# Layer 0 self rows: computed on chip through a transpose and a projection instead of reloaded from table0, with shared storage for the sums and probabilities

A Trainium2 kernel in raw Bass, reviewed for correctness before it was run.

## The reference

~~~python
import numpy as np
import jax
import jax.numpy as jnp
def _softmax(x, axis=-1):
    return jax.nn.softmax(x, axis=axis)
def _gelu(x):
    return jax.nn.gelu(x, approximate=True)
def _silu(x):
    return jax.nn.silu(x)
def _sigmoid(x):
    return jax.nn.sigmoid(x)
def _layernorm(x, axis=-1, eps=1e-05):
    m = jnp.mean(x, axis=axis, keepdims=True)
    v = jnp.var(x, axis=axis, keepdims=True)
    return (x - m) / jnp.sqrt(v + eps)
def _scatter_add(tgt, idx, src, axis=0):
    return tgt.at[idx].add(src)
def _segment_sum(src, seg, n):
    return jax.ops.segment_sum(src, seg, n)
kernel_name = 'mk_adj_preln_d2_adj_r2_6a01e2'
def setup_inputs(seed: int=0):
    np.random.seed(seed)
    _w = jnp.asarray
    def _rec_inputs():
        import jax
        import jax.numpy as jnp
        _gk = jax.random.key(seed)
        x = -0.0005207 + 1.001 * jax.random.normal(jax.random.fold_in(_gk, 1), (8192, 128), jnp.float32)
        _a = jax.random.bernoulli(jax.random.fold_in(_gk, 2), 0.000488281, (8192, 8192))
        _a = jnp.logical_or(_a, jnp.swapaxes(_a, -1, -2))
        _a = jnp.logical_or(_a, jnp.eye(8192, dtype=bool))
        adj = _a.astype(jnp.int32)
        return (x, adj)
    x, adj = _rec_inputs()
    def _L0_gnn_setup():
        import jax, jax.numpy as jnp
        import numpy as np
        ALPHA = 0.2
        NEG_INF = -9000000000000000.0
        key = jax.random.key(seed)
        k1, k2, k3, k4 = jax.random.split(key, 4)
        N, F_in, F_out = (4096, 128, 128)
        x = jax.random.normal(k1, (N, F_in), dtype=jnp.float32)
        adj = jax.random.randint(k2, (N, N), 0, 2, dtype=jnp.int32)
        W = jax.random.normal(k3, (F_in, F_out), dtype=jnp.float32) * (1.0 / np.sqrt(F_in))
        a = jax.random.normal(k4, (2 * F_out, 1), dtype=jnp.float32) * 0.05
        return {'x': x, 'adj': adj, 'W': W, 'a': a}
    _L0_gnn_all = _L0_gnn_setup()
    _L0_gnn_in = {k: v for k, v in _L0_gnn_all.items() if k in ('W', 'a')}
    del _L0_gnn_all
    def _L1_gnn_setup():
        import math
        import jax, jax.numpy as jnp
        import numpy as np
        N = 4096
        F_IN = 128
        F_OUT = 128
        key = jax.random.key(seed)
        ks = jax.random.split(key, 9)
        s = 1.0 / math.sqrt(F_IN)
        return {'x': jax.random.normal(ks[0], (N, F_IN), dtype=jnp.float32), 'adj': jax.random.randint(ks[1], (N, N), 0, 2, dtype=jnp.int32), 'Wq': jax.random.uniform(ks[2], (F_OUT, F_IN), jnp.float32, -s, s), 'bq': jax.random.uniform(ks[3], (F_OUT,), jnp.float32, -s, s), 'Wk': jax.random.uniform(ks[4], (F_OUT, F_IN), jnp.float32, -s, s), 'bk': jax.random.uniform(ks[5], (F_OUT,), jnp.float32, -s, s), 'Wv': jax.random.uniform(ks[6], (F_OUT, F_IN), jnp.float32, -s, s), 'bv': jax.random.uniform(ks[7], (F_OUT,), jnp.float32, -s, s)}
    _L1_gnn_all = _L1_gnn_setup()
    _L1_gnn_in = {k: v for k, v in _L1_gnn_all.items() if k in ('Wq', 'bq', 'Wk', 'bk', 'Wv', 'bv')}
    del _L1_gnn_all
    return {'x': x, 'adj': adj, 'L0_gnn_W': _L0_gnn_in['W'], 'L0_gnn_a': _L0_gnn_in['a'], 'L1_gnn_Wq': _L1_gnn_in['Wq'], 'L1_gnn_bq': _L1_gnn_in['bq'], 'L1_gnn_Wk': _L1_gnn_in['Wk'], 'L1_gnn_bk': _L1_gnn_in['bk'], 'L1_gnn_Wv': _L1_gnn_in['Wv'], 'L1_gnn_bv': _L1_gnn_in['bv']}
def reference(x, adj, L0_gnn_W, L0_gnn_a, L1_gnn_Wq, L1_gnn_bq, L1_gnn_Wk, L1_gnn_bk, L1_gnn_Wv, L1_gnn_bv):
    import jax
    import jax.numpy as jnp
    def _L0_gnn_ref(x, adj, W, a):
        import jax, jax.numpy as jnp
        import numpy as np
        ALPHA = 0.2
        NEG_INF = -9000000000000000.0
        h = x @ W
        F_out = h.shape[1]
        a1 = a[:F_out, 0]
        a2 = a[F_out:, 0]
        s1 = h @ a1
        s2 = h @ a2
        e = jax.nn.leaky_relu(s1[:, None] + s2[None, :], negative_slope=ALPHA)
        scores = jnp.where(adj > 0, e, NEG_INF)
        attention = jax.nn.softmax(scores, axis=1)
        h_prime = attention @ h
        return jax.nn.elu(h_prime)
    def _L1_gnn_ref(x, adj, Wq, bq, Wk, bk, Wv, bv):
        import math
        import jax, jax.numpy as jnp
        import numpy as np
        N = 4096
        F_IN = 128
        F_OUT = 128
        q = x @ Wq.T + bq
        k = x @ Wk.T + bk
        v = x @ Wv.T + bv
        d = q.shape[-1]
        scores = q @ k.T / jnp.sqrt(jnp.asarray(d, q.dtype))
        neg = jnp.asarray(-9000000000000000.0, scores.dtype)
        scores = jnp.where(adj > 0, scores, neg)
        attention = jax.nn.softmax(scores, axis=-1)
        att = attention @ v
        return jax.nn.elu(att)
    h = jnp.maximum(_layernorm(x, axis=-1), 0.0)
    x = x + _L0_gnn_ref(h, adj, L0_gnn_W, L0_gnn_a)
    h = jnp.maximum(_layernorm(x, axis=-1), 0.0)
    x = x + _L1_gnn_ref(h, adj, L1_gnn_Wq, L1_gnn_bq, L1_gnn_Wk, L1_gnn_bk, L1_gnn_Wv, L1_gnn_bv)
    return x
_drawn_inputs = setup_inputs
def setup_inputs(seed=0):
    import zlib
    import numpy as np
    out = dict(_drawn_inputs(seed))
    spreads = {}
    factors = {'L1_gnn_Wq': 4.857, 'L1_gnn_bq': 8.0, 'L1_gnn_Wk': 4.468, 'L1_gnn_bk': 8.0}
    for name, (base, spread) in spreads.items():
        noise = np.random.default_rng([zlib.crc32(name.encode()), seed]).standard_normal(out[name].shape)
        drawn = base * np.exp(spread * noise) if base else spread * noise
        out[name] = jnp.asarray(drawn.astype(out[name].dtype))
    for name, factor in factors.items():
        out[name] = (out[name] * factor).astype(out[name].dtype)
    return out
~~~

## The kernel before

This version passed the check below.

Parts that the change does not touch are left out, as marked.

~~~python
from contextlib import ExitStack
import concourse.bass as bass
from concourse import mybir
P = 128
F32 = mybir.dt.float32
F16 = mybir.dt.float16
BF16 = mybir.dt.bfloat16
I32 = mybir.dt.int32
U32 = mybir.dt.uint32
U16 = mybir.dt.uint16
ALU = mybir.AluOpType
ACT = mybir.ActivationFunctionType
AX = mybir.AxisListType
NEG = -9000000000000000.0
ALPHA = 0.2
EPS = 1e-05
SEGS = 16
PLACE = 64
PARTS = 8
WORDS = 8 * PARTS
DEPTH = 3
ROUND = 1.5 * 2 ** 29
SLOTS = 24
REGULAR = 6
OVER = SLOTS - REGULAR
OWN = 1 + REGULAR
CHUNKS = 3
ROWS = OWN + CHUNKS
QCOLS = CHUNKS * 128
GROUP = 4
QUARTERS = 4
WIDTH = 132
LISTED = 129
DEALT = 155
def two_layer_graph_attention(nc, x, adj, W, a, Wq, bq, Wk, bk, Wv, bv, out):
    N, D = x.shape
    assert D == P and N == SEGS * 512
    T = N // P
    G = T // GROUP
    SCALE = float(D) ** -0.5
    DE = D + 1
    QUARTER = N // QUARTERS
# ... lines 43 to 45 left out
    table0 = nc.dram_tensor("table0", [N + 1, WIDTH], F32, kind="Internal").ap()
    table1 = nc.dram_tensor("table1", [N + 1, D], F32, kind="Internal").ap()
    with ExitStack() as ctx:
        ARENA = 53000
        arena = ctx.enter_context(nc.sbuf_tensor("arena", [P, ARENA], F32))
        psum = ctx.enter_context(nc.psum_tensor("psum", [P, 8, 512], F32))
        sem = lambda name: ctx.enter_context(nc.semaphore(name))
# ... lines 53 to 70 left out
        X = place([T, D])
# ... lines 72 to 78 left out
        obias = place([2, D])
        eps = place([1])
        bad = place([3])
        bad_row = place([1])
        flag = place([1], I32)
        common = top[0]
        diag = place([T], I32)
        neg_diag = place([T])
        self_s1 = place([T, 2])
        sum_all = place([T, QUARTERS])
        count_all = place([T])
        end_all = place([T])
        mid_all = place([T])
        len_all = place([T])
        idx_all = place([T, ROWS - 1], U32)
        slot_all = place([T, CHUNKS])
        pad_all = place([T, 1 + SLOTS], BF16)
        iota_q = place([CHUNKS])
        iota_over = place([OVER])
        iota_odd = place([QCOLS], F16)
        mine = place([GROUP, QCOLS])
        dist = place([2, QCOLS], F16)
        hot = place([GROUP, CHUNKS, OVER])
        idx_now = place([GROUP, ROWS - 1], U32)
        owned_list = place([GROUP, CHUNKS, DEALT])
        owned = owned_list[:, :, :, 0:P]
        early = top[0]
        Gt = place([GROUP, ROWS, WIDTH])
        weighted = place([CHUNKS, P])
        acc_sb = place([2, WIDTH])
        l10 = place([2, ROWS])
        slot_e = place([2, CHUNKS, OVER])
        S = place([2, 1 + SLOTS])
        neg_max = place([2, 1])
        gap = place([2, CHUNKS])
        p10 = place([2, ROWS])
        rinv = place([2, 1])
        pos = place([2, D])
        zexp = place([2, D])
        y = place([2, D])
        layers = top[0]
        top[0] = early
        weights = place([4, D])
        w_sb, wq_sb, wk_sb, wv_sb = (weights[:, n, :] for n in range(4))
        wk_bk = place([DE])
        cols = place([4])
        a1_c, a2_c, bq_c, bk_c = (cols[:, n:n + 1] for n in range(4))
        wT = place([2, D])
        spread = place([2, D])
        stats0 = place([T, 6])
        half_gap = place([T])
        mean = place([T])
        var = place([T])
        sd = place([T])
        rstd = place([T])
        shift = place([T])
        h_rows = place([2, 2, D])
        hT = place([2, 2 * P])
        wh_rows = place([4, 2, WIDTH])
        assert top[0] <= early + (GROUP * ROWS - 1) * WIDTH
        zeros = Gt[0:1, GROUP - 1, ROWS - 1, :]
        top[0] = layers
        ident16 = place([P], BF16)
        adj_sb = place([2, QUARTERS, QUARTER], I32)
        mask = place([2, N], BF16)
# ... lines 144 to 206 left out
        wzexp = place([D])
        wzpos = place([D])
        bank = lambda n: psum[:, n, :]
        V = [bank(0), bank(1)]
        deal_ps = [bank(2 + k)[:, 0:CHUNKS * DEALT].rearrange("p (c k) -> p c k", c=CHUNKS) for k in range(2)]
        acc_ps = [bank(4), bank(5)]
        by_slot_ps = [bank(6)[:, 32 * k:32 * k + OVER] for k in range(2)]
        max_ps = [bank(6)[:, 64 + 8 * k:64 + 8 * k + CHUNKS] for k in range(2)]
        ends_ps = bank(7)[:, 0:2]
        bad_ps = bank(7)[0:1, 104:105]
        own_ps = [bank(k)[:, 0:CHUNKS * P].rearrange("p (c q) -> p c q", c=CHUNKS) for k in range(2)]
        uq_ps = [bank(2 + k)[:, 0:CHUNKS * DE].rearrange("p (c d) -> p c d", c=CHUNKS) for k in range(2)]
        h_col_ps = bank(7)[:, 0:P]
        u_ps = bank(7)[:, 128:128 + DE]
        accT_ps = [bank(4 + k)[:, 256:256 + P] for k in range(2)]
        o_ps = [bank(4 + k)[:, 384:384 + D] for k in range(2)]
        consts_in = sem("consts_in")
        x_in = [sem(f"x_in{k}") for k in range(4)]
        diag_in = sem("diag_in")
# ... lines 226 to 260 left out
        pick_done = sem("pick_done")
        idx_done = sem("idx_done")
        idx_kept = sem("idx_kept")
        owned_done = sem("owned_done")
        bad_done = sem("bad_done")
        bad_summed = sem("bad_summed")
        flag_done = sem("flag_done")
        rows_in = [sem(f"rows_in{k}") for k in range(GROUP)]
        self_in = [sem(f"self_in{k}") for k in range(GROUP)]
        e_done = sem("e_done")
        score_done = sem("score_done")
        slot_e_done = sem("slot_e_done")
        scattered = sem("scattered")
        s_done = sem("s_done")
        max_done = sem("max_done")
        max_spread = sem("max_spread")
        gap_done = sem("gap_done")
        p_done = sem("p_done")
        weighted_done = sem("weighted_done")
# ... lines 280 to 343 left out
        w_x_done = sem("w_x_done")
        WCH = 512
        WCHUNKS = N // WCH
        PER_QUARTER = max(QUARTER // WCH, 1)
        WTILES = WCH // P
        wpsS = [bank(0), bank(1)]
        wpsT = [bank(2), bank(3)]
        block = ctx.enter_context(nc.Block())
        PICK, LATE, DONE = 3, 6, 7
        PAIRS = T // 2
        UNITS = T // 2
        def live(t, lag):
            return not isinstance(t, int) or 0 <= t - lag < T
        def at_least(eng, what, n):
            if not isinstance(n, int) or n > 0:
                eng.wait_ge(what, n)
        def unrolled(body, end):
            for g in range(end):
                body(g)
# ... lines 363 to 380 left out
        def _(sp):
# ... lines 382 to 385 left out
                  .then_inc(adj_in[k][q], 16)
            for n, w in enumerate((W, Wq, Wk, Wv)):
                sp.dma_start(weights[:, n, :], w).then_inc(consts_in, 16)
            for n, v in enumerate((a[0:D, :], a[D:2 * D, :], col(bq), col(bk))):
                sp.dma_start(cols[:, n:n + 1], v).then_inc(consts_in, 16)
            sp.dma_start(bvrow[0:1, :], bv.rearrange("(o d) -> o d", o=1)).then_inc(consts_in, 16)
            for n in range(2):
                for q in range(QUARTERS):
                    load_adj(n, n, q)
            def load_self(v, k):
                sp.dma_start(Gt[:, k, 0, :], table0[bass.ds(v * P + 1, P), :]).then_inc(self_in[k], 16)
            def load_group(g):
                for b in range(GROUP):
                    s = g * GROUP + b
                    if live(s, -2):
                        for q in range(QUARTERS):
                            sp.wait_ge(mask_done, QUARTERS * s + q + 1)
                            load_adj(s + 2, b % 2, q)
                    if isinstance(s, int) and s == 5:
                        sp.wait_ge(zeros_in, 32)
                        for k in range(4):
                            sp.wait_ge(table0_in[k], 16 * UNITS // 4)
                        load_self(0, 0)
                    if not isinstance(s, int) or 5 <= s < T + 4:
                        at_least(sp, summed, s - 7)
                        load_self(s - 4, b)
                    if b == 2 and (not isinstance(g, int) or 0 <= g - 3 < G):
                        sp.wait_ge(stage_done, (g - 2) * GROUP)
                        sp.dma_start(table1[1:N + 1, :].rearrange("(t p) d -> p t d", p=P)
                                     [:, bass.ds((g - 3) * GROUP, GROUP), :], stage[:, :, :]).then_inc(table1_in, 16)
            bodies(sp, load_group, 4, 15, 19)
            sp.wait_ge(flag_done, 1)
            whole = sp.value_load(flag[0:1, 0:1], min_val=0, max_val=1)
            with sp.If(whole > 0):
                sp.wait_ge(x_done, T)
# ... lines 421 to 436 left out
            with sp.Else():
# ... lines 438 to 442 left out
                def own_rows(g):
                    for b in range(GROUP):
                        t = g * GROUP + b
                        sp.wait_ge(summed, T + t - 3)
                        sp.dma_start(Gt[:, b, 0, 0:D], table1[bass.ds(t * P + 1, P), :]).then_inc(self_in[b], 16)
                    if not isinstance(g, int) or g >= 2:
                        write_out(g - 2)
# ... lines 450 to 454 left out
        def _(pool):
            small = dict(channel_multiplier=0, allow_small_or_imprecise_dtypes=True)
            scratch_u, scratch_p, scratch_q = hT[:, 0, 0:P], h_rows.rearrange("p a b d -> p (a b d)"), mine[:, 0, :]
            nc.gpsimd.memset(ones[:, :], 1.0).then_inc(pool_consts, 1)
            pool.wait_ge(pool_consts, 1)
            nc.gpsimd.affine_select(out=ident[:, :], in_=ones[:, 0:P], compare_op=ALU.is_equal, fill=0.0, base=0,
# ... lines 461 to 468 left out
            nc.gpsimd.memset(wh_rows[:, :, :, :], 1.0).then_inc(pool_consts, 1)
            nc.gpsimd.memset(Gt[:, GROUP - 1, ROWS - 1, :], 0.0).then_inc(pool_consts, 1)
            nc.gpsimd.iota(iota_over[:, :], pattern=[[1, OVER]], base=0, **small).then_inc(pool_consts, 1)
            nc.gpsimd.iota(part_c[:, :], pattern=[[PLACE, PARTS], [0, 8]], base=0, **small).then_inc(pool_consts, 1)
# ... lines 473 to 520 left out
        def _(dve):
# ... lines 522 to 539 left out
            DVE_CONSTS = 9 + SEGS
# ... lines 541 to 605 left out
            DECODE = 11
# ... lines 607 to 672 left out
            def split(tile, r, pair):
# ... lines 674 to 676 left out
                nc.vector.scalar_tensor_tensor(out=mid_all[:, at], in0=ends_ps, scalar=-2.0, in1=over16[:, :],
                                               op0=ALU.mult, op1=ALU.add).then_inc(split_done, 1)
                nc.vector.tensor_scalar(end_all[:, at], ends_ps, 1.0, None, ALU.mult).then_inc(split_done, 1)
            def mark(v, b):
                dve.wait_ge(dist_done, v + 1)
                nc.vector.tensor_scalar(mine[:, b, :], dist[:, b % 2, :], len_all[:, v:v + 1], None, ALU.is_lt)\
                  .then_inc(mine_done, 1)
            PICK_STEPS = 6
# ... lines 685 to 708 left out
                dve.wait_ge(idx_done, v + 1)
                nc.vector.tensor_copy(idx_all[:, at, :], idx_now[:, b:b + 1, :]).then_inc(pick_done, 1)
            cut_k = lambda w, k: w.rearrange("p (c o) -> p c o", o=1).to_broadcast([P, w.shape[1], k])
            def spread_scores(tt, k, r):
                dve.wait_ge(score_done, tt + 1)
                nc.vector.tensor_tensor(slot_e[:, k, :, :], hot[:, r, :, :], cut_k(l10[:, k, OWN:ROWS], OVER), ALU.mult)\
                  .then_inc(slot_e_done, 1)
            def score0(u, k, r, n):
                dve.wait_ge(rows_in[r], 16 * (ROWS - 1) * n)
                dve.wait_ge(self_in[r], 16 * n)
                nc.vector.tensor_scalar(e10[:, 0:OWN], Gt[:, r, 0:OWN, D], self_s1[:, u, 1:2], None, ALU.add).then_inc(e_done, 1)
                nc.vector.tensor_tensor(e10[:, OWN:ROWS], Gt[:, r, OWN:ROWS, D], owned_list[:, r, :, DEALT - 1], ALU.add)\
                  .then_inc(e_done, 1)
                dve.wait_ge(e_done, 2 * u + 2)
                nc.vector.scalar_tensor_tensor(out=l10[:, k, :], in0=e10[:, :], scalar=ALPHA, in1=e10[:, :],
                                               op0=ALU.mult, op1=ALU.max).then_inc(score_done, 1)
                spread_scores(u, k, r)
            def maxima(tt, k):
                nc.vector.tensor_tensor(S[:, k, 0:OWN], l10[:, k, 0:OWN], pad_all[:, tt % T, 0:OWN], ALU.add).then_inc(s_done, 1)
                dve.wait_ge(scattered, tt + 1)
                nc.vector.tensor_tensor(S[:, k, OWN:], by_slot_ps[k], pad_all[:, tt % T, OWN:], ALU.add).then_inc(s_done, 1)
                dve.wait_ge(s_done, 2 * tt + 2)
                nc.vector.tensor_reduce(neg_max[:, k, :], S[:, k, :], AX.X, ALU.max, negate=True).then_inc(max_done, 1)
            def below(tt, k):
                dve.wait_ge(max_spread, tt + 1)
                nc.vector.tensor_tensor(gap[:, k, :], l10[:, k, OWN:ROWS], max_ps[k], ALU.add).then_inc(gap_done, 1)
            def weigh(tt, k, r):
                dve.wait_ge(p_done, 2 * tt + 2)
                dve.wait_ge(owned_done, tt + 1)
                nc.vector.tensor_tensor(weighted[:, :, :], owned[:, r, :, :], cut_k(p10[:, k, OWN:ROWS], P), ALU.mult)\
                  .then_inc(weighted_done, 1)
            def add_slot(tt, k, r, c, width):
                if c:
                    dve.wait_ge(chained, OWN * tt + c)
                    nc.vector.scalar_tensor_tensor(out=acc_sb[:, k, 0:width], in0=Gt[:, r, c, 0:width], scalar=p10[:, k, c:c + 1],
                                                   in1=acc_sb[:, k, 0:width], op0=ALU.mult, op1=ALU.add).then_inc(chained, 1)
                else:
                    nc.vector.tensor_scalar(acc_sb[:, k, 0:width], Gt[:, r, 0, 0:width], p10[:, k, 0:1], None, ALU.mult)\
                      .then_inc(chained, 1)
            def total(tt, k, width):
                dve.wait_ge(acc_done, tt + 1)
                dve.wait_ge(chained, OWN * (tt + 1))
                nc.vector.tensor_tensor(acc_sb[:, k, 0:width], acc_ps[k][:, 0:width], acc_sb[:, k, 0:width], ALU.add)\
                  .then_inc(summed, 1)
                dve.wait_ge(summed, tt + 1)
                nc.vector.reciprocal(rinv[:, k, :], acc_sb[:, k, width - 1:width]).then_inc(rinv_done, 1)
            def finish(w, tt, k):
                at = bass.ds(w, 1)
                at_least(dve, x_done, tt - 1)
# ... lines 758 to 763 left out
            def measure(w, b):
                dve.wait_ge(x_done, w + 1)
                nc.vector.bn_stats(stats[:, b, :], X[:, bass.ds(w, 1), :]).then_inc(stats_done, 1)
            def moments(g):
                def after(n):
# ... lines 769 to 795 left out
            def survey(g):
                for b in range(GROUP):
# ... lines 798 to 802 left out
                        at_least(dve, packed, t)
                        hide_diag(t + 1, (b + 1) % 2)
                    if live(t, LATE):
                        score0(u, u % 2, u % GROUP, u // GROUP + 1)
                    if live(t, DONE):
                        weigh(w, w % 2, w % GROUP)
                    if live(t, PICK):
                        mark(v, v % GROUP)
                    for n in range(PARTS):
                        if n < OWN and live(t, DONE):
                            add_slot(w, w % 2, w % GROUP, n, D + 3)
                        if live(t, 0):
                            extract(t, b, n)
                    if live(t, LATE):
                        maxima(u, u % 2)
                    if live(t, DONE):
                        total(w, w % 2, D + 3)
                    if t < 3:
                        for i in range(12 * t, min(12 * t + 12, UNITS)):
                            keep_turned(i)
                            if i:
                                keep_rows(i - 1)
                        if t == 2:
# ... lines 826 to 846 left out
                    if t == T + 5:
                        dve.wait_ge(bad_summed, 1)
                        nc.vector.tensor_scalar(flag[0:1, :], bad_ps, 0.5, None, ALU.is_gt).then_inc(flag_done, 1)
            def judge():
                dve.wait_ge(mask_done, QUARTERS * T)
                dve.wait_ge(split_done, 3 * PAIRS)
                nc.vector.tensor_reduce(sums[:, :], sum_all[:, :, :], AX.X, ALU.add).then_inc(bad_done, 1)
                nc.vector.tensor_tensor(counts[:, :], count_all[:, :], self_s1[:, :, 0], ALU.add).then_inc(bad_done, 1)
                nc.vector.tensor_scalar(is_over[:, :], end_all[:, :], float(QCOLS), None, ALU.is_gt).then_inc(bad_done, 1)
                dve.wait_ge(bad_done, 2)
                nc.vector.tensor_tensor(sums[:, :], sums[:, :], counts[:, :], ALU.not_equal).then_inc(bad_done, 1)
                nc.vector.tensor_scalar(is_bare[:, :], counts[:, :], 1.0, None, ALU.is_lt).then_inc(bad_done, 1)
                dve.wait_ge(bad_done, 5)
                nc.vector.tensor_reduce(bad[:, 0:1], sums[:, :], AX.X, ALU.max).then_inc(bad_done, 1)
                nc.vector.tensor_reduce(bad[:, 1:2], is_over[:, :], AX.X, ALU.max).then_inc(bad_done, 1)
                nc.vector.tensor_reduce(bad[:, 2:3], is_bare[:, :], AX.X, ALU.max).then_inc(bad_done, 1)
                dve.wait_ge(bad_done, 8)
                nc.vector.tensor_reduce(bad_row[:, :], bad[:, :], AX.X, ALU.max).then_inc(bad_done, 1)
            unrolled(survey, 19)
            dve.wait_ge(flag_done, 1)
            whole = dve.value_load(flag[0:1, 0:1], min_val=0, max_val=1)
            with dve.If(whole > 0):
                def moments(nth):
                    with dve.Fori(0, T) as i:
                        dve.sem_inc(in_step, 1)
                        nc.vector.bn_stats(stats_w[:, bass.ds(i, 1), :], X[:, bass.ds(i, 1), :]).then_inc(w_stats_done, 1)
                    dve.wait_ge(w_stats_done, nth * T)
                    nc.vector.tensor_tensor(gap_w[:, :], stats_w[:, :, 1], stats_w[:, :, 4], ALU.subtract).then_inc(w_gap_done, 1)
# ... lines 875 to 889 left out
                for layer in range(2):
# ... lines 891 to 899 left out
                    with dve.Fori(0, T) as i:
# ... lines 901 to 924 left out
                        dve.wait_ge(w_pmax_done, t + 1)
                        nc.vector.tensor_scalar(wnmax[:, :], wnmax[:, :], -1.0, None, ALU.mult).then_inc(w_nmax_done, 1)
                        dve.wait_ge(w_exp_done, t + 1)
                        nc.vector.reciprocal(wrrec[:, :], wrsum[:, :]).then_inc(w_rrec_done, 1)
# ... lines 929 to 934 left out
                        dve.wait_ge(w_z_done, t + 1)
                        nc.vector.tensor_scalar(wzneg[:, :], wz[:, :], 0.0, None, ALU.min).then_inc(w_zneg_done, 1)
                        nc.vector.tensor_scalar(wzpos[:, :], wz[:, :], 0.0, -1.0, ALU.max, ALU.add).then_inc(w_zpos_done, 1)
                        dve.wait_ge(w_zexp_done, t + 1)
# ... lines 939 to 943 left out
            with dve.Else():
                def publish(t, b):
                    nc.vector.tensor_copy(idx_now[:, b:b + 1, :], idx_all[:, bass.ds(t, 1), :]).then_inc(idx_done, 1)
                def prepare(t, b):
                    at = bass.ds(t, 1)
# ... lines 949 to 951 left out
                    dve.wait_ge(dist_done, T + t + 1)
                    nc.vector.tensor_scalar(mine[:, b, :], dist[:, b % 2, :], len_all[:, at], None, ALU.is_lt)\
                      .then_inc(mine_done, 1)
                def keep_u(t, b):
                    dve.wait_ge(u_done, t + 1)
                    nc.vector.scalar_tensor_tensor(out=u_row[:, b, P:], in0=u_ps, scalar=SCALE, in1=scaled_bias[:, :],
                                                   op0=ALU.mult, op1=ALU.add).then_inc(u_kept, 1)
                def score1(u, b, k, n):
                    dve.wait_ge(rows_in[b], 16 * (ROWS - 1) * n)
                    dve.wait_ge(self_in[b], 16 * n)
                    dve.wait_ge(own_done, u + 1)
                    for c in range(CHUNKS):
                        ins = nc.vector.tensor_tensor_reduce(out=prod[:, OWN + c, :], in0=Gt[:, b, OWN + c, 0:DE],
                                                             in1=uq_ps[k][:, c, :], scale=1.0, scalar=0.0, op0=ALU.mult,
                                                             op1=ALU.add, accum_out=l10[:, k, OWN + c:OWN + c + 1])
                    ins.then_inc(score_done, 1)
                    spread_scores(T + u, k, b)
                    for c in range(OWN):
                        ins = nc.vector.tensor_tensor_reduce(out=prod[:, c, :], in0=Gt[:, b, c, 0:DE], in1=u_row[:, b, P:],
                                                             scale=1.0, scalar=0.0, op0=ALU.mult, op1=ALU.add,
                                                             accum_out=l10[:, k, c:c + 1])
                    ins.then_inc(e_done, 1)
                def attend(g):
                    for b in range(GROUP):
# ... lines 976 to 980 left out
                        if live(t, 1):
                            keep_u(t - 1, (b - 1) % GROUP)
                        if live(t, 2):
                            score1(t - 2, r, k, G + g + (b - 2) // GROUP + 1)
                        if live(t, 3):
                            dve.wait_ge(p_done, 2 * (T + t - 3) + 1)
                            for c in range(OWN):
                                add_slot(T + t - 3, m, back, c, DE)
                        if live(t, 2):
                            dve.wait_ge(e_done, 2 * T + t - 1)
                            maxima(T + t - 2, k)
                        if live(t, 3):
                            total(T + t - 3, m, DE)
                        if live(t, 0):
                            prepare(t, b)
                        if live(t, 2):
                            below(T + t - 2, k)
                        if live(t, 4):
                            finish(t - 4, T + t - 4, k)
                nc.vector.tensor_scalar(scaled_bias[:, :], mix_bias[:, 1, :], SCALE, None, ALU.mult).then_inc(dve_consts, 1)
                dve.wait_ge(dve_consts, DVE_CONSTS + 3)
                publish(0, 0)
                unrolled(attend, G + 1)
        @block.scalar
        def _(act):
            flat = adj.rearrange("n m -> (n m)")
            act.dma_start(diag[:, :], flat[0:N * N:N + 1].rearrange("(t p) -> p t", p=P),
                          allow_slow_non_contiguous=True).then_inc(diag_in, 16)
            act.preload_act_table_set("natural_log_exp_and_others")
            act.wait_ge(pool_consts, 15)
# ... lines 1011 to 1015 left out
            def start_rows(i):
                at_least(act, h_turned, i - 1)
                for n in range(2):
                    m = 2 * i + n
                    nc.scalar.activation(h_rows[:, i % 2, n, :], X[:, m, :], ACT.Relu, bias=shift[:, m:m + 1],
                                         scale=rstd[:, m:m + 1]).then_inc(h_done, 1)
            def measure_spans(t):
                nc.scalar.activation(dist[:, t % 2, :], iota_odd[:, :], ACT.Abs, bias=mid_all[:, t:t + 1]).then_inc(dist_done, 1)
            for q in range(QUARTERS):
                read_quarter(0, 0, q, 1)
            act.wait_ge(moment0, 5)
            nc.scalar.activation(sd[:, :], var[:, :], ACT.Ln, bias=eps[:, 0:1]).then_inc(root0_done, 1)
            act.wait_ge(root0_done, 1)
            nc.scalar.activation(sd[:, :], sd[:, :], ACT.Exp, scale=-0.5).then_inc(root0_done, 1)
            read_quarter(1, 1, 0, 1)
            act.wait_ge(shift0_done, 1)
            def post(tt, k, src):
                act.wait_ge(rinv_done, tt + 1)
                nc.scalar.activation(pos[:, k, :], src, ACT.Relu, scale=rinv[:, k, :])
                nc.scalar.activation(zexp[:, k, :], src, ACT.Exp, scale=rinv[:, k, :]).then_inc(post_done, 1)
            def prob_rows(tt, k):
                act.wait_ge(max_done, tt + 1)
                nc.scalar.activation(p10[:, k, 0:OWN], S[:, k, 0:OWN], ACT.Exp, bias=neg_max[:, k, :]).then_inc(p_done, 1)
            def prob_over(tt, k):
                act.wait_ge(gap_done, tt + 1)
                nc.scalar.activation(p10[:, k, OWN:ROWS], gap[:, k, :], ACT.Exp).then_inc(p_done, 1)
            def survey(g):
                for b in range(GROUP):
# ... lines 1044 to 1057 left out
                    quarter(1)
                    quarter(2)
                    if live(t, PICK):
                        act.wait_ge(deal_done, v + 1)
                        nc.scalar.activation(owned_list[:, v % GROUP, :, :], deal_ps[v % 2], ACT.Identity).then_inc(owned_done, 1)
                    if live(t, LATE):
                        prob_rows(u, u % 2)
                    if live(t, DONE):
                        post(w, w % 2, acc_sb[:, w % 2, 0:D])
                    quarter(3)
                    if t < 3:
                        for i in range(12 * t, min(12 * t + 12, UNITS)):
                            start_rows(i)
                    if b == 3 and 0 <= g - 2 < G:
                        act.wait_ge(moment1, 9 * (g - 2) + 5)
                        nc.scalar.activation(m_root[:, :], m_var[:, :], ACT.Ln, bias=eps[:, 0:1]).then_inc(root_done, 1)
                        act.wait_ge(root_done, 2 * (g - 2) + 1)
                        nc.scalar.activation(m_root[:, :], m_root[:, :], ACT.Exp, scale=-0.5).then_inc(root_done, 1)
                    if b < 2 and 0 <= g - 3 < G:
                        if b == 0:
                            act.wait_ge(shift_done, g - 2)
                            at_least(act, table1_in, 16 * (g - 3))
                        for n in (2 * b, 2 * b + 1):
                            nc.scalar.activation(stage[:, n:n + 1, :], X[:, bass.ds((g - 3) * GROUP + n, 1), :], ACT.Relu,
                                                 bias=m_shift[:, n:n + 1], scale=m_rstd[:, n:n + 1]).then_inc(stage_done, 1)
                    quarter(0)
            unrolled(survey, 19)
            act.wait_ge(flag_done, 1)
            whole = act.value_load(flag[0:1, 0:1], min_val=0, max_val=1)
            with act.If(whole > 0):
                def rows_h(m, to, signal):
                    nc.scalar.activation(to, X[:, bass.ds(m, 1), :], ACT.Relu, bias=shift_w[:, bass.ds(m, 1)],
                                         scale=rstd_w[:, bass.ds(m, 1)]).then_inc(signal, 1)
                for layer in range(2):
                    base = layer * T
# ... lines 1093 to 1095 left out
                    act.wait_ge(w_var_done, 2 * layer + 2)
                    nc.scalar.activation(sd_w[:, :], var_w[:, :], ACT.Sqrt, bias=eps[:, 0:1]).then_inc(w_sd_done, 1)
                    act.wait_ge(w_shift_done, layer + 1)
                    def stage_group(g, first, last):
# ... lines 1100 to 1104 left out
                    with act.Fori(0, T) as i:
# ... lines 1106 to 1110 left out
                        for c in range(WCHUNKS):
                            act.wait_ge(w_s_done, WCHUNKS * t + c + 1)
                            nc.scalar.activation(wS[:, c * WCH:(c + 1) * WCH], wpsS[c % 2], ACT.Identity,
                                                 bias=wcbias[:, 0:1], scale=1.0 if layer == 0 else SCALE).then_inc(w_s_moved, 1)
                        act.wait_ge(w_nmax_done, t + 1)
                        nc.scalar.activation(wS[:, :], wS[:, :], ACT.Exp, bias=wnmax[:, 0:1], accum_out=wrsum[:, 0:1])\
# ... lines 1117 to 1168 left out
        def _(pe):
# ... lines 1170 to 1188 left out
            def pack_end(tile, k, n, seg):
# ... lines 1190 to 1192 left out
                nc.tensor.matmul(V[k][:, n * P:(n + 1) * P], hide, off_diag[:, k, :], start=False, stop=False)
                nc.tensor.matmul(V[k], ones16[0:1, :], place16[0:1, :], start=False, stop=True).then_inc(packed, 1)
            pack(0, 0, range(SEGS))
            pack_end(0, 0, 0, 0)
# ... lines 1197 to 1230 left out
            def survey(g):
                for b in range(GROUP):
# ... lines 1233 to 1237 left out
                        pe.wait_ge(mine_done, v + 1)
                        at_least(pe, owned_done, v - 1)
                        for c in range(CHUNKS):
                            last = nc.tensor.matmul(deal_ps[v % 2][:, c, :], mine[:, v % GROUP, c * P:(c + 1) * P],
                                                    dealt[:, v % GROUP, :], start=True, stop=True)
                        last.then_inc(deal_done, 1)
                    if live(t, DONE):
                        at_least(pe, summed, w - 1)
                        sum_up(w, w % 2, w % GROUP, D + 3)
                    if live(t, -1):
                        at_least(pe, top_done, t)
                        pack(t + 1, (b + 1) % 2, range(0, 8))
                    if live(t, LATE):
                        spread_max(u, u % 2, u % GROUP)
                    if live(t, -1):
                        pack(t + 1, (b + 1) % 2, range(8, SEGS))
                        pack_end(t + 1, (b + 1) % 2, (b + 1) % GROUP, g + (b + 1) // GROUP)
                    if t < 3:
                        for i in range(12 * t, min(12 * t + 12, UNITS)):
                            turn_rows(i)
                            if i:
                                project_rows(i - 1)
                        if t == 2:
                            project_rows(UNITS - 1)
                    if b % 2 == 0 and live(t, 2):
                        pe.wait_ge(count_done, 4 * (t // 2))
                        nc.tensor.matmul(ends_ps, upto[:, :], over16[:, :], start=True, stop=True).then_inc(ends_done, 1)
                    if t == T + 4:
                        pe.wait_ge(bad_done, 9)
                        nc.tensor.matmul(bank(7)[:, 104:105], ones[:, 0:P], bad_row[:, :], start=True, stop=True)\
                          .then_inc(bad_summed, 1)
            unrolled(survey, 19)
            pe.wait_ge(flag_done, 1)
            whole = pe.value_load(flag[0:1, 0:1], min_val=0, max_val=1)
            with pe.If(whole > 0):
                for layer in range(2):
                    base = layer * T
                    def turn_chunk(i, first):
                        pe.wait_ge(w_h_done, (i + 1) * WTILES + base)
# ... lines 1277 to 1319 left out
            with pe.Else():
                def attend(g):
                    for b in range(GROUP):
# ... lines 1323 to 1327 left out
                        if live(t, 4):
                            pe.wait_ge(accn_done, t - 3)
                            nc.tensor.transpose(accT_ps[k], accn[:, k, :], ident[:, :]).then_inc(acc_turned, 1)
                        if live(t, 1):
                            j, m = (b - 1) % GROUP, (b - 1) % 2
                            pe.wait_ge(mine_done, T + t)
                            pe.wait_ge(u_kept, t)
                            for c in range(CHUNKS):
                                mine_c = mine[:, j, c * P:(c + 1) * P]
                                nc.tensor.matmul(own_ps[m][:, c, :], mine_c, ident[:, :], start=True, stop=True)
                                last = nc.tensor.matmul(uq_ps[m][:, c, :], mine_c, u_row[:, j, P:], start=True, stop=True)
                            last.then_inc(own_done, 1)
                        if live(t, 0):
                            pe.wait_ge(self_in[b], 16 * (G + g + 1))
                            at_least(pe, u_kept, t)
                            nc.tensor.transpose(h_col_ps, Gt[:, b, 0, 0:D], ident[:, :]).then_inc(h_col_done, 1)
                        if live(t, 2):
                            scatter(T + t - 2, k, r)
                        if live(t, 4):
                            pe.wait_ge(accT_done, t - 3)
                            nc.tensor.matmul(o_ps[k], accT[:, k, :], proj[:, 1, :], start=True, stop=False)
                            nc.tensor.matmul(o_ps[k], ones[0:1, 0:P], bvrow[0:1, :], start=False, stop=True).then_inc(o_done, 1)
                        if live(t, 0):
                            pe.wait_ge(h_col_sb, t + 1)
                            nc.tensor.matmul(u_ps, h_col[:, b % 2, :], mix[:, 1, :], start=True, stop=True).then_inc(u_done, 1)
                        if live(t, 2):
                            spread_max(T + t - 2, k, r)
                unrolled(attend, G + 1)
_INS = ['x', 'adj', 'L0_gnn_W', 'L0_gnn_a', 'L1_gnn_Wq', 'L1_gnn_bq', 'L1_gnn_Wk', 'L1_gnn_bk', 'L1_gnn_Wv', 'L1_gnn_bv']
_OUTS = [((8192, 128), 'float32')]
def kernel(**inputs):
# ... lines 1359 to 1364 left out
    for name in _INS:
        a = _np.ascontiguousarray(inputs[name])
        arrays[f"in_{name}_dram"] = a
        args.append(nc.dram_tensor(f"in_{name}_dram", a.shape, _mybir.dt.from_np(a.dtype), kind="ExternalInput").ap())
    for i, (shape, dtype) in enumerate(_OUTS):
        dt = _mybir.dt.from_np(_np.dtype(dtype))
        args.append(nc.dram_tensor(f"out_{i}_dram", shape, dt, kind="ExternalOutput").ap())
# ... lines 1372 to 1375 left out
~~~

## The change

The first layer no longer reads each tile's own projected rows back from DRAM. ScalarE normalises X into row 0 of Gt, TensorE transposes it, VectorE copies the result to `self_hT`, and a matmul with `ww` leaves the 130 projected columns in PSUM bank 7 for `score0` and `add_self`. The unit column that feeds the softmax denominator is had for free by letting `acc_sb` column D+2 share storage with `p10` column 0. `rstd` and `shift` move out of the set-up overlay so that they stay alive, and `self_in` now counts second-layer loads only.

~~~diff
--- before.py
+++ after.py
@@ -84,8 +84,10 @@
         common = top[0]
         diag = place([T], I32)
         neg_diag = place([T])
         self_s1 = place([T, 2])
+        rstd = place([T])
+        shift = place([T])
         sum_all = place([T, QUARTERS])
         count_all = place([T])
         end_all = place([T])
         mid_all = place([T])
@@ -101,18 +103,20 @@
         hot = place([GROUP, CHUNKS, OVER])
         idx_now = place([GROUP, ROWS - 1], U32)
         owned_list = place([GROUP, CHUNKS, DEALT])
         owned = owned_list[:, :, :, 0:P]
+        self_hT = place([P])
         early = top[0]
         Gt = place([GROUP, ROWS, WIDTH])
         weighted = place([CHUNKS, P])
-        acc_sb = place([2, WIDTH])
+        sums_p = place([2, D + 2 + ROWS])
+        acc_sb = sums_p[:, :, 0:D + 3]
+        p10 = sums_p[:, :, D + 2:]
         l10 = place([2, ROWS])
         slot_e = place([2, CHUNKS, OVER])
         S = place([2, 1 + SLOTS])
         neg_max = place([2, 1])
         gap = place([2, CHUNKS])
-        p10 = place([2, ROWS])
         rinv = place([2, 1])
         pos = place([2, D])
         zexp = place([2, D])
         y = place([2, D])
@@ -129,10 +133,8 @@
         half_gap = place([T])
         mean = place([T])
         var = place([T])
         sd = place([T])
-        rstd = place([T])
-        shift = place([T])
         h_rows = place([2, 2, D])
         hT = place([2, 2 * P])
         wh_rows = place([4, 2, WIDTH])
         assert top[0] <= early + (GROUP * ROWS - 1) * WIDTH
@@ -212,9 +214,11 @@
         acc_ps = [bank(4), bank(5)]
         by_slot_ps = [bank(6)[:, 32 * k:32 * k + OVER] for k in range(2)]
         max_ps = [bank(6)[:, 64 + 8 * k:64 + 8 * k + CHUNKS] for k in range(2)]
         ends_ps = bank(7)[:, 0:2]
-        bad_ps = bank(7)[0:1, 104:105]
+        bad_ps = bank(7)[0:1, 2:3]
+        self_ps = [bank(7)[:, 4 + (D + 2) * k:4 + (D + 2) * (k + 1)] for k in range(2)]
+        self_turned_ps = bank(7)[:, 384:384 + P]
         own_ps = [bank(k)[:, 0:CHUNKS * P].rearrange("p (c q) -> p c q", c=CHUNKS) for k in range(2)]
         uq_ps = [bank(2 + k)[:, 0:CHUNKS * DE].rearrange("p (c d) -> p c d", c=CHUNKS) for k in range(2)]
         h_col_ps = bank(7)[:, 0:P]
         u_ps = bank(7)[:, 128:128 + DE]
@@ -266,8 +270,12 @@
         bad_summed = sem("bad_summed")
         flag_done = sem("flag_done")
         rows_in = [sem(f"rows_in{k}") for k in range(GROUP)]
         self_in = [sem(f"self_in{k}") for k in range(GROUP)]
+        self_h_done = sem("self_h_done")
+        self_turned = sem("self_turned")
+        self_hT_done = sem("self_hT_done")
+        self_done = sem("self_done")
         e_done = sem("e_done")
         score_done = sem("score_done")
         slot_e_done = sem("slot_e_done")
         scattered = sem("scattered")
@@ -349,8 +357,9 @@
         wpsS = [bank(0), bank(1)]
         wpsT = [bank(2), bank(3)]
         block = ctx.enter_context(nc.Block())
         PICK, LATE, DONE = 3, 6, 7
+        NORM, TURN = 4, 5
         PAIRS = T // 2
         UNITS = T // 2
         def live(t, lag):
             return not isinstance(t, int) or 0 <= t - lag < T
@@ -391,25 +400,15 @@
             sp.dma_start(bvrow[0:1, :], bv.rearrange("(o d) -> o d", o=1)).then_inc(consts_in, 16)
             for n in range(2):
                 for q in range(QUARTERS):
                     load_adj(n, n, q)
-            def load_self(v, k):
-                sp.dma_start(Gt[:, k, 0, :], table0[bass.ds(v * P + 1, P), :]).then_inc(self_in[k], 16)
             def load_group(g):
                 for b in range(GROUP):
                     s = g * GROUP + b
                     if live(s, -2):
                         for q in range(QUARTERS):
                             sp.wait_ge(mask_done, QUARTERS * s + q + 1)
                             load_adj(s + 2, b % 2, q)
-                    if isinstance(s, int) and s == 5:
-                        sp.wait_ge(zeros_in, 32)
-                        for k in range(4):
-                            sp.wait_ge(table0_in[k], 16 * UNITS // 4)
-                        load_self(0, 0)
-                    if not isinstance(s, int) or 5 <= s < T + 4:
-                        at_least(sp, summed, s - 7)
-                        load_self(s - 4, b)
                     if b == 2 and (not isinstance(g, int) or 0 <= g - 3 < G):
                         sp.wait_ge(stage_done, (g - 2) * GROUP)
                         sp.dma_start(table1[1:N + 1, :].rearrange("(t p) d -> p t d", p=P)
                                      [:, bass.ds((g - 3) * GROUP, GROUP), :], stage[:, :, :]).then_inc(table1_in, 16)
@@ -714,13 +713,14 @@
                 nc.vector.tensor_tensor(slot_e[:, k, :, :], hot[:, r, :, :], cut_k(l10[:, k, OWN:ROWS], OVER), ALU.mult)\
                   .then_inc(slot_e_done, 1)
             def score0(u, k, r, n):
                 dve.wait_ge(rows_in[r], 16 * (ROWS - 1) * n)
-                dve.wait_ge(self_in[r], 16 * n)
-                nc.vector.tensor_scalar(e10[:, 0:OWN], Gt[:, r, 0:OWN, D], self_s1[:, u, 1:2], None, ALU.add).then_inc(e_done, 1)
+                dve.wait_ge(self_done, u + 1)
+                nc.vector.tensor_scalar(e10[:, 0:1], self_ps[k][:, D:D + 1], self_s1[:, u, 1:2], None, ALU.add).then_inc(e_done, 1)
+                nc.vector.tensor_scalar(e10[:, 1:OWN], Gt[:, r, 1:OWN, D], self_s1[:, u, 1:2], None, ALU.add).then_inc(e_done, 1)
                 nc.vector.tensor_tensor(e10[:, OWN:ROWS], Gt[:, r, OWN:ROWS, D], owned_list[:, r, :, DEALT - 1], ALU.add)\
                   .then_inc(e_done, 1)
-                dve.wait_ge(e_done, 2 * u + 2)
+                dve.wait_ge(e_done, 3 * u + 3)
                 nc.vector.scalar_tensor_tensor(out=l10[:, k, :], in0=e10[:, :], scalar=ALPHA, in1=e10[:, :],
                                                op0=ALU.mult, op1=ALU.max).then_inc(score_done, 1)
                 spread_scores(u, k, r)
             def maxima(tt, k):
@@ -744,8 +744,13 @@
                                                    in1=acc_sb[:, k, 0:width], op0=ALU.mult, op1=ALU.add).then_inc(chained, 1)
                 else:
                     nc.vector.tensor_scalar(acc_sb[:, k, 0:width], Gt[:, r, 0, 0:width], p10[:, k, 0:1], None, ALU.mult)\
                       .then_inc(chained, 1)
+            def add_self(tt, k):
+                nc.vector.tensor_scalar(acc_sb[:, k, 0:D + 2], self_ps[k], p10[:, k, 0:1], None, ALU.mult).then_inc(chained, 1)
+            def keep_self_turned(o):
+                dve.wait_ge(self_turned, o + 1)
+                nc.vector.tensor_copy(self_hT[:, :], self_turned_ps).then_inc(self_hT_done, 1)
             def total(tt, k, width):
                 dve.wait_ge(acc_done, tt + 1)
                 dve.wait_ge(chained, OWN * (tt + 1))
                 nc.vector.tensor_tensor(acc_sb[:, k, 0:width], acc_ps[k][:, 0:width], acc_sb[:, k, 0:width], ALU.add)\
@@ -808,12 +813,16 @@
                         weigh(w, w % 2, w % GROUP)
                     if live(t, PICK):
                         mark(v, v % GROUP)
                     for n in range(PARTS):
-                        if n < OWN and live(t, DONE):
+                        if n == 0 and live(t, DONE):
+                            add_self(w, w % 2)
+                        elif n < OWN and live(t, DONE):
                             add_slot(w, w % 2, w % GROUP, n, D + 3)
                         if live(t, 0):
                             extract(t, b, n)
+                    if live(t, TURN):
+                        keep_self_turned(t - TURN)
                     if live(t, LATE):
                         maxima(u, u % 2)
                     if live(t, DONE):
                         total(w, w % 2, D + 3)
@@ -957,9 +966,9 @@
                     nc.vector.scalar_tensor_tensor(out=u_row[:, b, P:], in0=u_ps, scalar=SCALE, in1=scaled_bias[:, :],
                                                    op0=ALU.mult, op1=ALU.add).then_inc(u_kept, 1)
                 def score1(u, b, k, n):
                     dve.wait_ge(rows_in[b], 16 * (ROWS - 1) * n)
-                    dve.wait_ge(self_in[b], 16 * n)
+                    dve.wait_ge(self_in[b], 16 * (n - G))
                     dve.wait_ge(own_done, u + 1)
                     for c in range(CHUNKS):
                         ins = nc.vector.tensor_tensor_reduce(out=prod[:, OWN + c, :], in0=Gt[:, b, OWN + c, 0:DE],
                                                              in1=uq_ps[k][:, c, :], scale=1.0, scalar=0.0, op0=ALU.mult,
@@ -986,9 +995,9 @@
                             dve.wait_ge(p_done, 2 * (T + t - 3) + 1)
                             for c in range(OWN):
                                 add_slot(T + t - 3, m, back, c, DE)
                         if live(t, 2):
-                            dve.wait_ge(e_done, 2 * T + t - 1)
+                            dve.wait_ge(e_done, 3 * T + t - 1)
                             maxima(T + t - 2, k)
                         if live(t, 3):
                             total(T + t - 3, m, DE)
                         if live(t, 0):
@@ -1063,8 +1072,13 @@
                     if live(t, LATE):
                         prob_rows(u, u % 2)
                     if live(t, DONE):
                         post(w, w % 2, acc_sb[:, w % 2, 0:D])
+                    if live(t, NORM):
+                        o = t - NORM
+                        at_least(act, self_turned, o - GROUP + 1)
+                        nc.scalar.activation(Gt[:, o % GROUP, 0, 0:D], X[:, o, :], ACT.Relu, bias=shift[:, o:o + 1],
+                                             scale=rstd[:, o:o + 1]).then_inc(self_h_done, 1)
                     quarter(3)
                     if t < 3:
                         for i in range(12 * t, min(12 * t + 12, UNITS)):
                             start_rows(i)
@@ -1243,8 +1257,13 @@
                         last.then_inc(deal_done, 1)
                     if live(t, DONE):
                         at_least(pe, summed, w - 1)
                         sum_up(w, w % 2, w % GROUP, D + 3)
+                    if live(t, TURN):
+                        o = t - TURN
+                        pe.wait_ge(self_h_done, o + 1)
+                        at_least(pe, chained, OWN * (o - 2) + 1)
+                        nc.tensor.transpose(self_turned_ps, Gt[:, o % GROUP, 0, 0:D], ident[:, :]).then_inc(self_turned, 1)
                     if live(t, -1):
                         at_least(pe, top_done, t)
                         pack(t + 1, (b + 1) % 2, range(0, 8))
                     if live(t, LATE):
@@ -1258,14 +1277,18 @@
                             if i:
                                 project_rows(i - 1)
                         if t == 2:
                             project_rows(UNITS - 1)
+                    if live(t, TURN):
+                        o = t - TURN
+                        pe.wait_ge(self_hT_done, o + 1)
+                        nc.tensor.matmul(self_ps[o % 2], self_hT[:, :], ww[:, :], start=True, stop=True).then_inc(self_done, 1)
                     if b % 2 == 0 and live(t, 2):
                         pe.wait_ge(count_done, 4 * (t // 2))
                         nc.tensor.matmul(ends_ps, upto[:, :], over16[:, :], start=True, stop=True).then_inc(ends_done, 1)
                     if t == T + 4:
                         pe.wait_ge(bad_done, 9)
-                        nc.tensor.matmul(bank(7)[:, 104:105], ones[:, 0:P], bad_row[:, :], start=True, stop=True)\
+                        nc.tensor.matmul(bank(7)[:, 2:3], ones[:, 0:P], bad_row[:, :], start=True, stop=True)\
                           .then_inc(bad_summed, 1)
             unrolled(survey, 19)
             pe.wait_ge(flag_done, 1)
             whole = pe.value_load(flag[0:1, 0:1], min_val=0, max_val=1)
@@ -1337,9 +1360,9 @@
                                 nc.tensor.matmul(own_ps[m][:, c, :], mine_c, ident[:, :], start=True, stop=True)
                                 last = nc.tensor.matmul(uq_ps[m][:, c, :], mine_c, u_row[:, j, P:], start=True, stop=True)
                             last.then_inc(own_done, 1)
                         if live(t, 0):
-                            pe.wait_ge(self_in[b], 16 * (G + g + 1))
+                            pe.wait_ge(self_in[b], 16 * (g + 1))
                             at_least(pe, u_kept, t)
                             nc.tensor.transpose(h_col_ps, Gt[:, b, 0, 0:D], ident[:, :]).then_inc(h_col_done, 1)
                         if live(t, 2):
                             scatter(T + t - 2, k, r)
~~~

## The check

The check is the build for the chip, then a run in the instruction-level simulator with its race detector on. The run must end, and the outputs must be finite and agree with the reference within bounds. The ways it can end:

A. it passes
B. a data race: two accesses to the same memory (SBUF, PSUM or DRAM) that nothing orders, a PSUM bank conflict among them
C. a semaphore race: a wait that different increments can meet, or an increment or clear that is not ordered with a wait and can change what the wait sees
D. deadlock or hang: instructions wait on each other for ever, whether the build finds the cycle, the simulator stops, or the run times out
E. NaN or inf turns up in an output or on the way
F. wrong values: finite, but they differ from the reference by more than the check allows
G. a read of memory that was never written or still holds another tile's data, or an access out of bounds
H. the build refuses the kernel: no space, an operand or instruction that the hardware rules do not allow, or a check of the builder such as low-precision accumulation
I. the chip stops the program with an error

## The review, before the run

**Self pipeline, step t.** ScalarE writes `Gt[:, o % GROUP, 0, 0:D]` at t = o+4. It waits `self_turned >= o-3`, so the transpose of o-4 is done. TensorE transposes at t = o+5 after `self_h_done >= o+1`. VectorE copies after `self_turned >= o+1`, and the matmul waits `self_hT_done >= o+1`. `score0(o)` at t = o+6 waits `self_done >= o+1`. Every awaited event lies earlier in program order, so there is no cycle. `self_hT` is single, but transpose o follows matmul o-1 on TensorE, so the overwrite is safe.

**self_ps reuse.** `at_least(pe, chained, OWN * (o - 2) + 1)` waits for `add_self(o-2)`, the last reader of that half. It stands before the transpose, so it also keeps step t's `score0` and `add_self` reads away from that bank 7 write. For o = 0 and 1 it is inactive. There `mine_done` (3 at t = 5, 4 at t = 6) puts the transpose behind earlier VectorE work, including `score0(0)`.

**Counts.** `e_done` gains 3 per layer 0 tile, and the waits 3u+3 and 3T+t-1 match. `chained` still gains 7 per tile. `self_in[b]` reaches 16(g+1), which matches `16 * (g + 1)` and `16 * (n - G)`.

**Aliased column.** Column 130 of `sums_p` is both `acc_sb[D+2]` and `p10[0]`. `add_self` writes 0:130, and slot 1 then adds onto `p10[0]` after a `chained` wait. `prob_rows(u)` rewrites it after `max_done`, behind `total(u-2)`. Layer 1 uses width 129 and never reaches it. The denominator is right.

**Overlay.** Gt row 0 falls on `weights[:, 0]`, `stats0` and `hT` for r = 0, 1, 2; r = 3 lies past `wh_rows`. ScalarE has waited `deal_done >= 2` by t = 4, which TensorE signals after its last `project_rows`. These overwrites are ordered. `finish(o)` changes X three steps after the normalisation reads it.

**Shapes and space.** `self_ps` covers columns 4–134 and 134–264, and `self_turned_ps` covers 384–512. `ends_ps` and `bad_ps` sit at 0–3, with no byte overlap. The arena grows by about 252 floats against 53000; the slack is not visible.

**Bank 7 as a whole: the place to trust least.** This bank used to hold only the ends and the flag sum during the survey. It now also carries `self_ps`, which VectorE reads at nearly every step. The Trainium skill's PSUM page says that TensorE writing while VectorE reads one bank and quadrant is a collision even at disjoint columns.

The ends matmul looks safe if `split` consumes it at the end of the same step; that call site is not shown.

The flag matmul is not closed. At t = T+4 = 68, TensorE issues the self matmul for o = 63, which raises `self_done` to 64. It then waits only `bad_done >= 9` and writes `bank(7)[:, 2:3]`. At t = 69, VectorE runs `score0(63)`, which waits only `rows_in` and `self_done >= 64` and reads `self_ps[1]`. It then runs `add_self(62)`, which reads `self_ps[0]`.

`bad_summed` is waited only at the end of step 69. The next TensorE events VectorE needs, `scattered >= 64` and `acc_done >= 63`, come after both reads. In the other direction `bad_done` comes from `judge`, which must run before these reads, or step 69 would deadlock on `scattered`. So nothing orders the flag matmul's write against two reads of the same bank. A `bad_summed` wait before `score0(63)`, or a flag matmul issued before the last self matmul, would close it.

Whether it is reported depends on the detector treating bank sharing by ordering or by overlap in time. The author's placing of the `chained` wait before the transpose, which the bytes alone do not need, suggests that bank discipline matters here.

**Numerics.** Same normalisation and, as far as shown, the same `ww`; no new risk seen.

A 0.34, B 0.53, C 0.01, D 0.02, E 0.01, F 0.03, G 0.01, H 0.04, I 0.01

Forecast: B

## The result

The version failed with a data race.

~~~text
PsumBankConflict: PSUM bank conflict (core 0): DVE READ(psum) and the earlier PE WRITE(psum) both use PSUM bank 7, partitions 0-31, and nothing orders them: the earlier instruction is PE instruction #2206 and engine DVE is only synchronized with PE instructions through #2205. Two engines may not access one 2048-byte PSUM bank within the same 32-partition quadrant at the same time, reads included and whether or not their bytes overlap (here partitions 0-127 on PE and 0-127 on DVE): the bank is one single-ported RAM per partition and the hardware does not arbitrate. On trn2 the NEFF runs to completion and NRT reports TRAINIUM_NC_ERROR_TYPE_PSUM_COLLISION (NRT_EXEC_COMPLETED_WITH_ERR, code 1004), a colliding read can return corrupted data and a colliding Activation or DVE write is mostly dropped; measured for every pairing of a PE write, an Activation read or write and a DVE read or write in one block, clean across quadrants and across banks. Order the two with a semaphore wait, or put them on different banks. (neuron-cc's scheduler fences such pairs, in a pass concourse does not run; Tile serializes the accesses to each PSUM bank.)
Prior Instruction I-22356 :  PE Matmult wait:S[bad_done]>=9 out=[dt.float32@psum_set+3586:[[4096, 128], [1, 1]]] in=[dt.float32@arena_set+9614:[[53000, 128], [1, 1]], dt.float32@arena_set+8320:[[53000, 128], [1, 128]]] start_tensor_calc=True stop_tensor_calc=True tile_size=(128, 128) tile_position=(0, 0)  update:S[bad_summed]++1
Current Instruction I-11502 : DVE TensorScalarPtr wait:S[self_done]>=64 out=[dt.float32@arena_set+52090:[[53000, 128], [1, 1]]] in=[dt.float32@psum_set+3846:[[4096, 128], [1, 1]], dt.float32@arena_set+9873:[[53000, 128], [1, 1]]] op0=AluOpType.add reverse0=False op1=AluOpType.bypass reverse1=False apply_transpose=False is_tensor_scalar_addr=False is_scalar_tensor_tensor=False is_tensor_tensor_scan=False negate_second_output=False  update:S[e_done]++1
~~~

## The repair

A later version passed the same check. Against the failing version:

~~~diff
--- before.py
+++ after.py
@@ -209,19 +209,19 @@
         wzexp = place([D])
         wzpos = place([D])
         bank = lambda n: psum[:, n, :]
         V = [bank(0), bank(1)]
         deal_ps = [bank(2 + k)[:, 0:CHUNKS * DEALT].rearrange("p (c k) -> p c k", c=CHUNKS) for k in range(2)]
         acc_ps = [bank(4), bank(5)]
         by_slot_ps = [bank(6)[:, 32 * k:32 * k + OVER] for k in range(2)]
         max_ps = [bank(6)[:, 64 + 8 * k:64 + 8 * k + CHUNKS] for k in range(2)]
         ends_ps = bank(7)[:, 0:2]
-        bad_ps = bank(7)[0:1, 2:3]
+        bad_ps = bank(2)[0:1, 480:481]
         self_ps = [bank(7)[:, 4 + (D + 2) * k:4 + (D + 2) * (k + 1)] for k in range(2)]
         self_turned_ps = bank(7)[:, 384:384 + P]
         own_ps = [bank(k)[:, 0:CHUNKS * P].rearrange("p (c q) -> p c q", c=CHUNKS) for k in range(2)]
         uq_ps = [bank(2 + k)[:, 0:CHUNKS * DE].rearrange("p (c d) -> p c d", c=CHUNKS) for k in range(2)]
         h_col_ps = bank(7)[:, 0:P]
         u_ps = bank(7)[:, 128:128 + DE]
         accT_ps = [bank(4 + k)[:, 256:256 + P] for k in range(2)]
         o_ps = [bank(4 + k)[:, 384:384 + D] for k in range(2)]
         consts_in = sem("consts_in")
@@ -1281,19 +1281,20 @@
                     if live(t, TURN):
                         o = t - TURN
                         pe.wait_ge(self_hT_done, o + 1)
                         nc.tensor.matmul(self_ps[o % 2], self_hT[:, :], ww[:, :], start=True, stop=True).then_inc(self_done, 1)
                     if b % 2 == 0 and live(t, 2):
                         pe.wait_ge(count_done, 4 * (t // 2))
                         nc.tensor.matmul(ends_ps, upto[:, :], over16[:, :], start=True, stop=True).then_inc(ends_done, 1)
                     if t == T + 4:
                         pe.wait_ge(bad_done, 9)
-                        nc.tensor.matmul(bank(7)[:, 2:3], ones[:, 0:P], bad_row[:, :], start=True, stop=True)\
+                        pe.wait_ge(owned_done, T)
+                        nc.tensor.matmul(bank(2)[:, 480:481], ones[:, 0:P], bad_row[:, :], start=True, stop=True)\
                           .then_inc(bad_summed, 1)
             unrolled(survey, 19)
             pe.wait_ge(flag_done, 1)
             whole = pe.value_load(flag[0:1, 0:1], min_val=0, max_val=1)
             with pe.If(whole > 0):
                 for layer in range(2):
                     base = layer * T
                     def turn_chunk(i, first):
                         pe.wait_ge(w_h_done, (i + 1) * WTILES + base)
~~~

## Which parts matter

Each of these was run through the same check:

- only the part of the repair at lines 218 to 218 (from `bad_ps = bank(7)[0:1, 2:3]`) of the failing version: failed with a data race, as before
- only the part of the repair at lines 1290 to 1290 (from `nc.tensor.matmul(bank(7)[:, 2:3], ones[:, 0:P], bad_row[:, :], start=T`) of the failing version: read memory that it had not written, or went out of bounds ("RuntimeError: Attempt to read data for psum tensor psum (id: 1) accessed memory that's uninitialized")

## Why

**The fault.** The change puts `self_ps` and `self_turned_ps` into PSUM bank 7 and leaves the flag matmul there too, moved from column 104 to column 2. The columns are disjoint, but the rule the checker enforces goes by bank and quadrant. VectorE at step 69 now reads bank 7, which TensorE's flag matmul of step 68 writes, and no wait separates them.

**The instructions in the message.** The write is at `psum_set+3586`, which is 7·512 + 2: the flag matmul into `bank(7)[:, 2:3]`. The read is at `psum_set+3846`, which is 7·512 + 262. `self_ps[1]` starts at 4 + 130 = 134, and 134 + 128 = 262 is its column D. The read waits `self_done` >= 64 and increments `e_done`. That is the first instruction of `score0(63)`, issued at t = 69 because LATE is 6.

**The order of events.**
- TensorE at t = 68 issues the self matmul for o = 63, which raises `self_done` to 64.
- The ends matmul is not issued there, since t − 2 = 66 is not below T = 64. The flag matmul therefore comes directly next, behind `pe.wait_ge(bad_done, 9)`.
- VectorE at t = 69 enters `score0(63)` after `dve.wait_ge(self_done, u + 1)`. That covers TensorE up to the self matmul and not the flag matmul behind it. This agrees with the message: synchronised through #2205, while the writer is #2206.
- `dve.wait_ge(bad_summed, 1)` stands at the end of step 69, after the read.

The opposite order is not enforced either. `bad_done` comes from `judge`. VectorE's `maxima(63)` waits for `scattered`, whose next TensorE increment lies behind the flag matmul, so `judge` must come before `maxima(63)`. The lines between `score0` and `maxima` contain no call of it, so it precedes `score0(63)`, and its increments say nothing about that read.

`add_self(62)` reads `self_ps[0]` in the same step and is unordered in the same way. The checker stopped at the first pair.

**The repair.** Two lines act together: the matmul now writes `bank(2)[:, 480:481]`, and `bad_ps` becomes `bank(2)[0:1, 480:481]`.
- Changing only `bad_ps` left the write in bank 7, and the same kind of race came back.
- Taking only the part at line 1290, which moves the matmul, gave a read of unwritten PSUM. Column 2 of bank 7 lies between `ends_ps` (0 and 1) and `self_ps` (from 4), so nothing fills it any more. That flag read stands after `score0(63)` in VectorE's order.
- Both together pass.

The repair cures the conflict, because the flag write no longer shares a bank with the two reads. The flag's own read is still ordered by `bad_summed`.

`pe.wait_ge(owned_done, T)` guards the new bank. `deal_ps[0]` lies in bank 2 and ScalarE reads it, last for tile 62. Of `owned_done` itself, the TensorE code shown had asked only for 62, which covers tiles 0 to 61. At t = 68, however, TensorE has also waited `self_h_done` >= 64, and ScalarE issues that normalisation at t = 67, after its `deal_ps` copies of tiles 62 and 63. By the code shown the read was therefore already ordered, through ScalarE's program order, and the new wait states that order outright. The repair was not run without it.

Another candidate is a `bad_summed` wait on VectorE before `score0(63)` (not run).

The aliasing of `p10` with `acc_sb`, the new `e_done` and `self_in` counts and the move of `rstd` and `shift` have nothing to do with the failure. The repair leaves them alone and passes.

## On a chip

Yes, whenever the two accesses overlap in time: the Trainium skill's PSUM page says that a TensorE write meeting a VectorE read in one bank and quadrant raises `PSUM_COLLISION`, ends the run with status 1004 and can give the reader wrong data, even at disjoint columns. The read here feeds tile 63's self score. How often the two would overlap on silicon is not shown.

## The review in hindsight

The review chose B and named the instruction pair that the checker reported. The deciding step was to treat bank 7 as one resource and ask which wait covers the last matmul in it: TensorE "waits only `bad_done >= 9` and writes `bank(7)[:, 2:3]`", while `score0(63)` "waits only `rows_in` and `self_done >= 64`". It checked the other direction too, through `judge` and `scattered`, and saw that `bad_summed` is waited too late. The addresses in the message confirm both ends.

Of its two suggested cures, the `bad_summed` wait before `score0(63)` follows from the code shown. The other, a flag matmul "issued before the last self matmul", is looser. Placed before `pe.wait_ge(self_hT_done, o + 1)`, it could meet `keep_self_turned(63)`, which reads bank 7 in the same step; whether it does depends on where `judge` is called, which is left out. Neither was run.

## What to carry to other kernels

When a change gives a quiet PSUM bank a new tenant, list every old access to that bank, the one-off writes at the tail of the loop included, and find the wait that orders each against the new reads and writes. Disjoint columns do not help: the rule is per bank and 32-partition quadrant. A semaphore raised by one matmul says nothing about the next matmul on the same engine. When a PSUM value moves to another bank, move writer and reader together and check who else still reads or writes the new bank.
